# A change to a kernel

A Trainium2 kernel in raw Bass for eight cores. Each change is traced through the code before it is run; then its result is given, and at the end why.

## The inputs

From the reference program:

~~~python
kernel_name = 'mk_prb_d1_jaxref_1024_b75b6d'
def setup_inputs(seed: int = 0):
    np.random.seed(seed)
    _w = jnp.asarray
    def _L0_attn_setup():
        import jax, jax.numpy as jnp
        import numpy as np
        import math
        E = 1024
        H = 16
        D = 32
        DEPTH = 12
        LAMBDA_INIT = 0.8 - 0.6 * math.exp(-0.3 * DEPTH)
        B, T = (4, 1024)
        EPS = 1e-05
        key = jax.random.key(seed)
        ks = jax.random.split(key, 10)
        s = 0.02
        return {'x': jax.random.normal(ks[0], (B, T, E), jnp.float32), 'Wq': jax.random.normal(ks[1], (E, E), jnp.float32) * s, 'Wk': jax.random.normal(ks[2], (E, E), jnp.float32) * s, 'Wv': jax.random.normal(ks[3], (E, E), jnp.float32) * s, 'Wo': jax.random.normal(ks[4], (E, E), jnp.float32) * s, 'lambda_q1': jax.random.normal(ks[5], (D,), jnp.float32) * 0.1, 'lambda_k1': jax.random.normal(ks[6], (D,), jnp.float32) * 0.1, 'lambda_q2': jax.random.normal(ks[7], (D,), jnp.float32) * 0.1, 'lambda_k2': jax.random.normal(ks[8], (D,), jnp.float32) * 0.1, 'g': jnp.ones((2 * D,), jnp.float32)}
    _L0_attn_in = _L0_attn_setup()
    def _L0_ffn_setup():
        import jax, jax.numpy as jnp
        import numpy as np
        D_IN, D_HID = (1024, 4096)
        def _ternary(key, shape):
            return jax.random.randint(key, shape, -1, 2).astype(jnp.float32)
        def _tlin(x, w, s):
            return jnp.einsum('bsi,oi->bso', x, w) * s
        key = jax.random.key(seed)
        ks = jax.random.split(key, 12)
        inv = lambda fan: 1.0 / np.sqrt(fan).astype(np.float32)
        return {'x': jax.random.normal(ks[0], (4, 2048, D_IN), dtype=jnp.float32), 'w1_w': _ternary(ks[1], (D_HID, D_IN)), 'w1_s': jax.random.uniform(ks[2], (D_HID,), dtype=jnp.float32) * inv(D_IN), 'w2_w': _ternary(ks[3], (D_HID, D_IN)), 'w2_s': jax.random.uniform(ks[4], (D_HID,), dtype=jnp.float32) * inv(D_IN), 'h1_w': _ternary(ks[5], (D_HID, D_HID)), 'h1_s': jax.random.uniform(ks[6], (D_HID,), dtype=jnp.float32) * inv(D_HID), 'h2_w': _ternary(ks[7], (D_HID, D_HID)), 'h2_s': jax.random.uniform(ks[8], (D_HID,), dtype=jnp.float32) * inv(D_HID), 'w3_w': _ternary(ks[9], (D_IN, D_HID)), 'w3_s': jax.random.uniform(ks[10], (D_IN,), dtype=jnp.float32) * inv(D_HID)}
    _L0_ffn_in = _L0_ffn_setup()
    _d = {
        "L0_attn_x": _L0_attn_in["x"],
        "L0_attn_Wq": _L0_attn_in["Wq"],
        "L0_attn_Wk": _L0_attn_in["Wk"],
        "L0_attn_Wv": _L0_attn_in["Wv"],
        "L0_attn_Wo": _L0_attn_in["Wo"],
        "L0_attn_lambda_q1": _L0_attn_in["lambda_q1"],
        "L0_attn_lambda_k1": _L0_attn_in["lambda_k1"],
        "L0_attn_lambda_q2": _L0_attn_in["lambda_q2"],
        "L0_attn_lambda_k2": _L0_attn_in["lambda_k2"],
        "L0_attn_g": _L0_attn_in["g"],
        "L0_ffn_w1_w": _L0_ffn_in["w1_w"],
        "L0_ffn_w1_s": _L0_ffn_in["w1_s"],
        "L0_ffn_w2_w": _L0_ffn_in["w2_w"],
        "L0_ffn_w2_s": _L0_ffn_in["w2_s"],
        "L0_ffn_h1_w": _L0_ffn_in["h1_w"],
        "L0_ffn_h1_s": _L0_ffn_in["h1_s"],
        "L0_ffn_h2_w": _L0_ffn_in["h2_w"],
        "L0_ffn_h2_s": _L0_ffn_in["h2_s"],
        "L0_ffn_w3_w": _L0_ffn_in["w3_w"],
        "L0_ffn_w3_s": _L0_ffn_in["w3_s"],
    }
    _x0 = _d["L0_attn_x"]
    _d["L0_attn_x"] = jax.random.normal(jax.random.fold_in(jax.random.key(seed), 1), (4, 4096, 1024), dtype=_x0.dtype)
    del _x0
    return _d
~~~

## The kernel

This version passes the check below. Parts that the changes do not touch are left out, as marked.

~~~python
import math
import contextlib
import numpy as np
import concourse.bass as bass
import concourse.mybir as mybir
from concourse.bass_utils import run_bass_kernel_spmd
F32 = mybir.dt.float32
BF16 = mybir.dt.bfloat16
AF = mybir.ActivationFunctionType
OP = mybir.AluOpType
AX = mybir.AxisListType.X
SEQ, OWN, DM = 4096, 2048, 1024
NG = 8
NQC = 4
NST = 16
QT = 512
LAMBDA_INIT = 0.8 - 0.6 * math.exp(-0.3 * 12)
ONE_M_LI = 1.0 - LAMBDA_INIT
QK_SCALE = 32.0 ** -0.25
EPS = 1e-5
Z_SHIFT = 40
GELU_BATCH = 4
C_MM = 0.216
C_S = 0.43
C_AV = 0.54
C_EXP = 2.25
C_ADD = 2.29
C_V512 = 0.75
C_A512 = 0.63
C_GELU = 4.8
LAG = 0.2
AHEAD = 160
BEHIND = 16
TAIL_FILL = 64
class Sem:
    __slots__ = ("h", "n")
    def __init__(self, h):
        self.h = h
        self.n = 0
class Lane:
    def __init__(self, name, sem):
        self.name = name
        self.sem = sem
        self.q = []
        self.passed = {}
    def _waits(self, after):
        out = []
        for tok in after:
            if tok is None:
                continue
            s, v = tok
            if v <= 0 or self.passed.get(id(s), 0) >= v:
                continue
            self.passed[id(s)] = v
            out.append((s, v))
        return out
    def op(self, fn, after=(), mark=True):
        waits = self._waits(after)
        if mark:
            self.sem.n += 1
        self.q.append((waits, fn, (self.sem, 1) if mark else None))
        return (self.sem, self.sem.n) if mark else None
    def dma(self, fn, sem, after=()):
        waits = self._waits(after)
        sem.n += 16
        self.q.append((waits, fn, (sem, 16)))
        return (sem, sem.n)
    def hold(self, after):
        waits = self._waits(after)
        if waits:
            self.q.append((waits, None, None))
    def body(self):
        def run(eng):
            for waits, fn, inc in self.q:
                for s, v in waits:
                    eng.wait_ge(s.h, v)
                if fn is None:
                    continue
                ins = fn(eng)
                if inc is not None:
                    ins.then_inc(inc[0].h, inc[1])
        return run
class Ring:
    def __init__(self, aps, sems=None):
        self.aps = aps
        self.sems = sems
        self.free = [() for _ in aps]
        self.i = -1
    def take(self):
        self.i = (self.i + 1) % len(self.aps)
        return self.i, self.aps[self.i], self.free[self.i]
def build():
    nc = bass.Bass("TRN2", target_bir_lowering=False)
    D = nc.dram_tensor
    x_d = D("x", [SEQ, DM], F32, kind="ExternalInput").ap()
# ... lines 96 to 103 left out
    sc_d = D("scales", [128, 128], F32, kind="ExternalInput").ap()
    w3s_d = D("w3sb", [128, 1024], F32, kind="ExternalInput").ap()
    g_d = D("g128", [128, 1], F32, kind="ExternalInput").ap()
    lv_d = D("lamvec", [128, 128], F32, kind="ExternalInput").ap()
# ... lines 108 to 114 left out
    def sem(n):
        return Sem(stack.enter_context(nc.semaphore(n)))
    def sems(n, k):
        return [sem(f"{n}{i}") for i in range(k)]
    pe = Lane("tensor", sem("s_pe"))
    act = Lane("scalar", sem("s_act"))
    dve = Lane("vector", sem("s_dve"))
    pool = Lane("gpsimd", sem("s_pool"))
    sp = Lane("sync", sem("s_sp"))
    def A(n, s, d):
        return nc.alloc_sbuf_tensor(n, s, d).ap()
# ... lines 126 to 131 left out
    diag16 = A("diag16", [16, 16], F32)
    epsb = A("epsb", [128, 1], F32)
    zshb = A("zshb", [128, 1], F32)
    scl = A("scl", [128, 128], F32)
# ... lines 136 to 142 left out
    kmx = A("kmx", [16, 8], F32)
    qmx = A("qmx", [16, 4], F32)
    mx2 = A("mx2", [16, 4], F32)
    kbuf = [A(f"kb{i}", [128, 2048], BF16) for i in range(2)]
    vbuf = [A(f"vb{i}", [128, 2048], BF16) for i in range(2)]
    qbuf = [A(f"qb{i}", [128, 512], BF16) for i in range(2)]
    wbuf = [A(f"wb{i}", [128, 4096], BF16) for i in range(5)]
    bufX = A("bufX", [128, 16384], BF16)
    wring = Ring(wbuf, sems("s_w", 5))
    def fetch_w(src):
        i, ap, free = wring.take()
        tok = pool.dma(lambda e, d=ap, s=src: e.dma_start(d, s), wring.sems[i], free)
        wring.free[i] = ()
        return i, ap, tok
    def drop_w(i, tok):
        wring.free[i] = (tok,)
    s_c = sems("s_c", 4)
    chain = [None]
    def fill(fn):
        chain[0] = pool.op(fn, [chain[0]])
        return chain[0]
    fill(lambda e: e.memset(identb, 0.0))
    t_id = fill(lambda e: e.affine_select(
        out=identb, in_=identb, compare_op=OP.not_equal, fill=1.0, base=0,
        pattern=[[-1, 128]], channel_multiplier=1))
    t_epsb = fill(lambda e: e.memset(epsb, EPS))
    wv = [fetch_w(wv_d[0]), fetch_w(wv_d[1])]
    wk = [fetch_w(wk_d[0]), fetch_w(wk_d[1])]
    s_wq = sem("s_wq")
    t_wq = pool.dma(lambda e: e.dma_start(bufX[:, 0:8192], wq_d), s_wq)
    fill(lambda e: e.memset(band, 0.0))
    fill(lambda e: e.memset(band[0:64, 32:33], 1.0))
# ... lines 175 to 179 left out
    fill(lambda e: e.memset(ones16, 1.0))
    fill(lambda e: e.memset(zshb, Z_SHIFT * math.log(2.0)))
    fill(lambda e: e.memset(lamv, 1.0))
    fill(lambda e: e.memset(ident16, 0.0))
    t_const = fill(lambda e: e.affine_select(
        out=ident16, in_=ident16, compare_op=OP.not_equal, fill=1.0, base=0,
        pattern=[[-1, 16]], channel_multiplier=1))
    t_scl = pool.dma(lambda e: e.dma_start(scl, sc_d), s_c[0])
    t_g = pool.dma(lambda e: e.dma_start(g128, g_d), s_c[1])
    t_lv = pool.dma(lambda e: e.dma_start(lvs, lv_d), s_c[2])
    top = contextlib.ExitStack()
    xn_own = top.enter_context(nc.sbuf_tensor("xn_own", [128, 16384], BF16)).ap()
    ph1 = contextlib.ExitStack()
    def S1(n, s, d):
        return ph1.enter_context(nc.sbuf_tensor(n, s, d)).ap()
# ... lines 195 to 200 left out
    pstat = [ph1.enter_context(nc.psum_tensor(f"pstat{i}", [128, 512], F32)).ap()
             for i in range(2)]
    ptr = Ring([ph1.enter_context(nc.psum_tensor(f"ptr{i}", [128, 512], F32)).ap().bitcast(BF16)
                for i in range(2)])
    ppj = Ring([ph1.enter_context(nc.psum_tensor(f"ppj{i}", [128, 512], F32)).ap()
                for i in range(4)])
    def own_blk(b):
        return xn_own[:, 4096 * b:4096 * (b + 1)]
    blk_tok = [[None] * 4 for _ in range(8)]
    oth_free = [(), ()]
    tiles = {}
    def ln_load(j):
        i, xap, free = xt.take()
        tiles[j] = (i, xap, sp.dma(
            lambda e: e.dma_start(xap, x_d[128 * j:128 * (j + 1), :]), xt.sems[i], free))
    def ln_stats(j):
        i, xap, t_x = tiles[j]
        _, st, stfree = lnst.take()
        dve.op(lambda e: e.bn_stats(st[:, 0:6], xap[:, 0:512]), [t_x, *stfree])
        t1 = dve.op(lambda e: e.bn_stats(st[:, 6:12], xap[:, 512:1024]))
        t2 = dve.op(lambda e: e.bn_aggr(st[:, 12:14], st[:, 0:12]), [t1])
        t3 = act.op(lambda e: e.activation(st[:, 14:15], st[:, 13:14], AF.Ln, bias=epsb,
                                           scale=1.0), [t2, t_epsb])
        t4 = act.op(lambda e: e.activation(st[:, 15:16], st[:, 14:15], AF.Exp, scale=-0.5), [t3])
        tiles[j] = (i, xap, lnst.i, st, t4)
    def ln_norm(j):
        i, xap, si, st, t_rs = tiles[j]
        _, nb, nfree = xnb.take()
        t_n = dve.op(lambda e: e.tensor_scalar(nb, xap, st[:, 12:13], st[:, 15:16],
                                               OP.subtract, OP.mult), [t_rs, *nfree])
        xt.free[i] = (t_n,)
        lnst.free[si] = (t_n,)
        tiles[j] = (xnb.i, nb, t_n)
    def ln_turn(j):
        ni, nb, t_n = tiles.pop(j)
        b, tt = divmod(j, 4)
        pi, pt, pfree = ptr.take()
        for c in range(8):
            t_t = pe.op(lambda e, c=c: e.transpose(pt[:, 128 * c:128 * (c + 1)],
                                                   nb[:, 128 * c:128 * (c + 1)], identb),
                        [t_n, t_id, *pfree] if c == 0 else (), mark=(c == 7))
        xnb.free[ni] = (t_t,)
# ... lines 243 to 247 left out
        ptr.free[pi] = (t_e,)
        blk_tok[b][tt] = t_e
    def ln_steps():
        for j in range(-3, 32):
            if j + 3 < 32:
                ln_load(j + 3)
            if 0 <= j + 1 < 32:
                ln_norm(j + 1)
            if 0 <= j + 2 < 32:
                ln_stats(j + 2)
            if j >= 0:
                ln_turn(j)
                yield
# ... lines 261 to 264 left out
    def proj_block(b):
# ... lines 266 to 273 left out
        late = []
        def stage(kind):
            if kind not in st_tiles:
                i, ap, free = stg.take()
                st_tiles[kind] = (i, ap, free)
            return st_tiles[kind]
        def emit_stat(kind, g, sq_i, t_sq):
            p = pstat[0] if kind == "k" else pstat[1]
            sf = stat_free[0 if kind == "k" else 1]
            t = pe.op(lambda e: e.matmul(p, band[:, 32 - 2 * g:160 - 2 * g], sqb.aps[sq_i],
                                         start=(g == 0), stop=(g == 7)),
                      [t_sq, t_band, *(sf if g == 0 else ())])
            sqb.free[sq_i] = (t,)
            if g == 7:
                dst = kmx[:, b:b + 1] if kind == "k" else qmx[:, b:b + 1]
                t_r = dve.op(lambda e: e.reduce_max(dst, p[0:16, :], axis=AX), [t])
                stat_free[0 if kind == "k" else 1] = (t_r,)
                w_last["mx"] = t_r
        for n, (kind, a, dh) in enumerate(groups):
# ... lines 293 to 346 left out
    for _ in range(4):
# ... lines 348 to 350 left out
    for kind, ws in (("v", wv), ("k", wk)):
# ... lines 352 to 364 left out
    t2 = dve.op(lambda e: e.tensor_mul(lmt[:, 32:64], lvs[:, 64:96], lvs[:, 96:128]))
# ... lines 366 to 376 left out
    t0b = [ph2.enter_context(nc.sbuf_tensor(f"t0b{i}", [128, 1024], F32)).ap() for i in range(2)]
    astg = Ring([ph2.enter_context(nc.sbuf_tensor(f"astg{i}", [128, 1536], BF16)).ap()
                 for i in range(3)], sems("s_as", 3))
    pM = [ph2.enter_context(nc.psum_tensor(f"pM{i}", [128, 1024], F32)).ap() for i in range(4)]
# ... lines 381 to 402 left out
    def load_v(u):
        if u >= len(units):
            return
        v_tok[u] = sp.dma(lambda e: e.dma_start(vbuf[u % 2], v_s[units[u][1]]),
                          s_v[u % 2], [*stores, *v_free[u % 2]])
    load_kq(0)
    load_v(0)
    load_kq(1)
    load_v(1)
    w12 = None
    for ot in range(32):
        if ot % 2 == 0:
            w12 = fetch_w(w12_d[ot // 2])
        wo_ = 2048 * (ot % 2)
        wap, t_w = w12[1], w12[2]
        ai, ast, afree = astg.take()
        for hf in range(2):
            pu, pw = pM[2 * hf], pM[2 * hf + 1]
            for which, pp in ((0, pu), (1, pw)):
                for ic in range(8):
                    lhs = wap[:, wo_ + 1024 * which + 128 * ic:wo_ + 1024 * which + 128 * (ic + 1)]
                    for cc in range(2):
                        rhs = xn_own[:, 4096 * (2 * hf + cc) + 512 * ic:
                                     4096 * (2 * hf + cc) + 512 * (ic + 1)]
                        first = ic == 0 and cc == 0
                        last = ic == 7 and cc == 1
                        tk = pe.op(lambda e, pp=pp, lhs=lhs, rhs=rhs, ic=ic, cc=cc: e.matmul(
                            pp[:, 512 * cc:512 * (cc + 1)], lhs, rhs,
                            start=(ic == 0), stop=(ic == 7)),
                            [t_w, *pM_free[2 * hf + which]] if first else (), mark=last)
                if which == 0:
                    t_u = tk
            t_si = act.op(lambda e, pu=pu, hf=hf, ot=ot: e.activation(
                t0b[hf], pu, AF.Silu, scale=s1s[:, ot:ot + 1]), [t_u, t_scl, *t0_free[hf]])
            pM_free[2 * hf] = (t_si,)
            if hf == 0:
                dve.op(lambda e, pw=pw, ot=ot: e.scalar_tensor_tensor(
                    bufX[:, 512 * ot:512 * (ot + 1)], pw[:, 0:512], s2s[:, ot:ot + 1],
                    t0b[0][:, 0:512], OP.mult, OP.mult), [t_si, tk, t_scl, w_last["q"]])
                t_v = dve.op(lambda e, pw=pw, ot=ot, ast=ast: e.scalar_tensor_tensor(
                    ast[:, 0:512], pw[:, 512:1024], s2s[:, ot:ot + 1],
                    t0b[0][:, 512:1024], OP.mult, OP.mult), afree)
                a_tok[ot] = t_v
            else:
                t_v = dve.op(lambda e, pw=pw, ot=ot, ast=ast: e.scalar_tensor_tensor(
                    ast[:, 512:1536], pw, s2s[:, ot:ot + 1],
                    t0b[1], OP.mult, OP.mult), [t_si, tk])
            t0_free[hf] = (t_v,)
            pM_free[2 * hf + 1] = (t_v,)
        if ot % 2 == 1:
            drop_w(w12[0], tk)
        t_as = sp.dma(lambda e, ast=ast, ot=ot: e.dma_start(
            a_s[:, :, 512 * ot:512 * (ot + 1)].rearrange("c p t -> p c t"),
            ast.rearrange("p (c t) -> p c t", c=3)), astg.sems[ai], [t_v])
        astg.free[ai] = (t_as,)
        a_stores.append(t_as)
    t_w12 = tk
    ph2.close()
    top.close()
    ph3 = contextlib.ExitStack()
    def S3(n, s, d):
        return ph3.enter_context(nc.sbuf_tensor(n, s, d)).ap()
    bufY = S3("bufY", [128, 16384], BF16)
    cat = S3("cat", [128, NG * QT], BF16)
    gst = Ring([S3(f"gst{i}", [128, GELU_BATCH * 512], F32) for i in range(2)])
    eb = [S3(f"e{i}", [128, 2048], BF16) for i in range(4)]
# ... lines 469 to 472 left out
    cp = S3("cp", [128, 512], F32)
    rA = S3("rA", [128, 512], F32)
    rB = S3("rB", [128, 512], F32)
    csq = S3("csq", [128, 512], BF16)
    w3sb = S3("w3bc", [128, 1024], F32)
    xo = Ring([S3(f"xo{i}", [128, 512], F32) for i in range(4)], sems("s_xo", 4))
    ft = Ring([S3(f"ft{i}", [128, 512], F32) for i in range(2)], sems("s_ft", 2))
    s_x = sem("s_bx")
    psS = ph3.enter_context(nc.psum_tensor("psS", [128, 2560], F32)).ap()
    psA = ph3.enter_context(nc.psum_tensor("psA", [128, 512], F32)).ap()
    psF = [ph3.enter_context(nc.psum_tensor(f"psF{i}", [128, 512], F32)).ap() for i in range(2)]
    p2_done = [t_w12, *pM_free[0], *pM_free[1], *pM_free[2], *pM_free[3], *a_stores]
    act.hold(p2_done)
    dve.hold(p2_done)
    sp.hold(p2_done)
    t_w3s = sp.dma(lambda e: e.dma_start(w3sb, w3s_d), s_c[3])
    f_free = [tuple(pM_free[3]), tuple(pM_free[3])]
    fstate = {"cur": 1, "n": 0, "len": 0}
    def f_take(length):
        fstate["cur"] ^= 1
        fstate["n"] = 0
        fstate["len"] = length
        return fstate["cur"]
    now = {"pe": 0.0, "act": 0.0, "dve": 0.0}
    def adv(engine, took, *ready):
        now[engine] = max(now[engine], *ready) + took if ready else now[engine] + took
        return now[engine]
    cat_tok = {}
    wo_due = []
    f_store = {}
    def h_stage(src_d, src, dst, ssc, src_tok):
        dst_tok = [None] * 32
        held = []
        for ot in range(32):
            wi, wap, t_w = fetch_w(src_d[ot])
            b = f_take(32)
            pf = psF[b]
            for ic in range(32):
                tk = pe.op(lambda e, pf=pf, wap=wap, ic=ic: e.matmul(
                    pf, wap[:, 128 * ic:128 * (ic + 1)], src[:, 512 * ic:512 * (ic + 1)],
                    start=(ic == 0), stop=(ic == 31)),
                    [src_tok[ic], *((t_w, *f_free[b]) if ic == 0 else ())], mark=(ic == 31))
                t_f = adv("pe", C_MM)
                fstate["n"] += 1
                if ic < 31:
                    yield
            drop_w(wi, tk)
            if ot % GELU_BATCH == 0:
                gi, gap, gfree = gst.take()
            o = 512 * (ot % GELU_BATCH)
            t_e = dve.op(lambda e, gap=gap, o=o, pf=pf, ot=ot: e.tensor_scalar(
                gap[:, o:o + 512], pf, ssc[:, ot:ot + 1], None, OP.mult), [tk, *gfree])
            f_free[b] = (t_e,)
            t_f = adv("dve", C_V512, t_f)
            if ot % GELU_BATCH == GELU_BATCH - 1:
                o0 = 512 * (ot + 1 - GELU_BATCH)
                t_g_ = act.op(lambda e, gap=gap, o0=o0: e.activation(
                    dst[:, o0:o0 + 512 * GELU_BATCH], gap, AF.Gelu), [t_e])
                gst.free[gi] = (t_g_,)
                for k in range(GELU_BATCH):
                    dst_tok[ot - k] = t_g_
                adv("act", C_GELU, t_f)
            yield
            if ot % 4 == 3:
                yield from wo_maybe()
        last_pe[0] = tk
        return dst_tok
    last_pe = [None]
    def x_loader(srcs):
        queue = []
        def ahead():
            if srcs:
                src, t = srcs.pop(0)
                xi, xap, xfree = xo.take()
                queue.append((xi, xap, sp.dma(lambda e: e.dma_start(xap, src), xo.sems[xi],
                                              [*xfree, t])))
        def nxt():
            ahead()
            return queue.pop(0)
        ahead()
        ahead()
        return nxt
    def w3_stage(c, src, src_tok):
        x_next = x_loader([(x_d[512 * c + 128 * tt:512 * c + 128 * (tt + 1),
                                512 * dh:512 * (dh + 1)], None)
                           for dh in range(2) for tt in range(4)])
        for dh in range(2):
            ws = [fetch_w(w3_d[4 * dh + s]) for s in range(4)]
            for tt in range(4):
                r0 = 512 * c + 128 * tt
                xi, xap, t_x = x_next()
                b = f_take(32)
                pf = psF[b]
                for ic in range(32):
                    wsl = ws[ic // 8]
                    lastw = ic % 8 == 7 and (tt == 3 or ic == 31)
                    tk = pe.op(lambda e, pf=pf, wsl=wsl, ic=ic, tt=tt: e.matmul(
                        pf, src[:, 512 * ic + 128 * tt:512 * ic + 128 * (tt + 1)],
                        wsl[1][:, 512 * (ic % 8):512 * (ic % 8 + 1)],
                        start=(ic == 0), stop=(ic == 31)),
                        [src_tok[ic], wsl[2], *(f_free[b] if ic == 0 else ())], mark=lastw)
                    t_f = adv("pe", C_MM)
                    if lastw and tt == 3:
                        drop_w(wsl[0], tk)
                    fstate["n"] += 1
                    if ic < 31:
                        yield
                ti, tap, tfree = ft.take()
                t_a = dve.op(lambda e, tap=tap, pf=pf, dh=dh: e.tensor_mul(
                    tap, pf, w3sb[:, 512 * dh:512 * (dh + 1)]), [tk, t_w3s, *tfree])
                f_free[b] = (t_a,)
                t_b = dve.op(lambda e, tap=tap, xap=xap: e.tensor_add(tap, tap, xap), [t_a, t_x])
                adv("dve", 2 * C_V512, t_f)
                xo.free[xi] = (t_b,)
                t_s = sp.dma(lambda e, tap=tap, r0=r0, dh=dh: e.dma_start(
                    f_s[r0:r0 + 128, 512 * dh:512 * (dh + 1)], tap), ft.sems[ti], [t_b])
                ft.free[ti] = (t_s,)
                f_store[(c, tt, dh)] = t_s
                yield
                if tt == 3:
                    yield from wo_maybe()
        last_pe[0] = tk
    out_toks = []
    def wo_stage(c):
        x_next = x_loader([(f_s[512 * c + 128 * tt:512 * c + 128 * (tt + 1),
                                512 * dh:512 * (dh + 1)], f_store[(c, tt, dh)])
                           for dh in range(2) for tt in range(4)])
        for dh in range(2):
            wi, wap, t_w = fetch_w(wo_d[dh])
            for tt in range(4):
                r0 = 512 * c + 128 * tt
                xi, xap, t_x = x_next()
                b = f_take(8)
                pf = psF[b]
                for g in range(NG):
                    tk = pe.op(lambda e, pf=pf, wap=wap, g=g, tt=tt: e.matmul(
                        pf, cat[:, QT * g + 128 * tt:QT * g + 128 * (tt + 1)],
                        wap[:, 512 * g:512 * (g + 1)], start=(g == 0), stop=(g == 7)),
                        [cat_tok[(c, g)], *((t_w, *f_free[b]) if g == 0 else ())],
                        mark=(g == 7))
                    t_f = adv("pe", C_MM)
                    fstate["n"] += 1
                    if g < 7:
                        yield
                ti, tap, tfree = ft.take()
                t_o = dve.op(lambda e, tap=tap, pf=pf, xap=xap: e.tensor_add(tap, pf, xap),
                             [tk, t_x, *tfree])
                adv("dve", C_V512, t_f)
                f_free[b] = (t_o,)
                xo.free[xi] = (t_o,)
                t_s = sp.dma(lambda e, tap=tap, r0=r0, dh=dh: e.dma_start(
                    out_d[r0:r0 + 128, 512 * dh:512 * (dh + 1)], tap), ft.sems[ti], [t_o])
                ft.free[ti] = (t_s,)
                out_toks.append(t_s)
                yield
            drop_w(wi, tk)
        cat_free[0] = tk
    cat_free = [None]
    def wo_maybe():
        while wo_due and (wo_due[0], 3, 1) in f_store:
            yield from wo_stage(wo_due.pop(0))
    def ffn():
        a, b = bufX, bufY
        a1_tok = a_tok
        for c in range(NQC):
            a2_tok = yield from h_stage(h1_d, a, b, h1s, a1_tok)
            a3_tok = yield from h_stage(h2_d, b, a, h2s, a2_tok)
            if c + 1 < NQC:
                t_ld = sp.dma(lambda e, b=b, c=c: e.dma_start(b, a_s[c]), s_x, [last_pe[0]])
                a1_tok = [t_ld] * 32
            yield from w3_stage(c, a, a3_tok)
            a, b = b, a
        yield from wo_maybe()
    filler = ffn()
    def pump(n):
        for k in range(n):
            if next(filler, "end") == "end":
                return k
        return n
    steps = [(u, kt) for u in range(len(units)) for kt in range(NST)]
    e_free = [(), (), (), ()]
    s_tok, x_tok, x3_tok, add_tok, av_tok = {}, {}, {}, {}, {}
    t_s, t_x, t_x3, t_a = {}, {}, {}, {}
    av_free = [tuple(pM_free[2])]
    acc_prev = [None]
    accb_free = [()]
    def s_bank(i, h):
        return (4 * i + h) % 5
    def exp_parts(i):
        return ((0, 1), (1, 3), (3, 4)) if s_bank(i, 0) == 4 else ((0, 2), (2, 3), (3, 4))
    def emit_s(i):
        u, kt = steps[i]
        kb, qb = kbuf[u % 2], qbuf[u % 2]
        after = [k_tok[u], q_tok[u]]
        after += [x3_tok[i - 1]] if i else [*pM_free[0], *pM_free[1], *pM_free[2]]
        for h in range(4):
            o = 512 * s_bank(i, h)
            tk = pe.op(lambda e, h=h, o=o: e.matmul(
                psS[:, o:o + 512], kb[32 * h:32 * (h + 1), 128 * kt:128 * (kt + 1)],
                qb[32 * h:32 * (h + 1), :], start=True, stop=True,
                tile_position=(32 * h, 0)), after if h == 0 else (), mark=(h == 3))
        s_tok[i] = tk
        t_s[i] = adv("pe", C_S, t_x3.get(i - 1, 0) + LAG)
        if kt == NST - 1:
            k_free[u % 2] = (tk,)
            q_free[u % 2] = (tk,)
            load_kq(u + 2)
    def emit_exp(i):
        u, kt = steps[i]
        hd = units[u][1]
        ee = eb[i % 4]
        for lo, hi in exp_parts(i):
            o = 512 * s_bank(i, lo)
            tk = act.op(lambda e, lo=lo, hi=hi, o=o: e.activation(
                ee[:, 512 * lo:512 * hi], psS[:, o:o + 512 * (hi - lo)], AF.Exp,
                bias=biasb[:, hd:hd + 1]),
                [s_tok[i], t_bias, *e_free[i % 4]] if lo == 0 else ())
            if hi == 3:
                x3_tok[i] = tk
        x_tok[i] = tk
        t_x[i] = adv("act", C_EXP, t_s[i] + LAG, t_a.get(i - 4, 0) + LAG)
        t_x3[i] = t_x[i] - C_A512
    def emit_av(i):
        u, kt = steps[i]
        vb = vbuf[u % 2]
        ee = eb[i % 4]
        after = [x_tok[i], v_tok[u], *(av_free[0] if kt == 0 else ())]
        for h in range(4):
            r, m = divmod(h, 2)
            o = 64 * (kt + 16 * r)
            tk = pe.op(lambda e, h=h, m=m, r=r, o=o: e.matmul(
                psA[64 * m:64 * (m + 1), :], vb[:, o:o + 64], ee[:, 512 * h:512 * (h + 1)],
                start=(kt == 0 and r == 0), stop=(kt == NST - 1 and r == 1),
                tile_position=(0, 64 * m)),
                after if h == 0 else (), mark=(h == 3))
        av_tok[i] = tk
        adv("pe", C_AV, t_x[i])
        if kt == NST - 1:
            v_free[u % 2] = (tk,)
            load_v(u + 2)
            t_ev = dve.op(lambda e: e.tensor_copy(sA, psA), [tk, sA_free[0]])
            av_free[0] = (t_ev,)
            finish(u, add_tok[i], t_ev, max(t_a[i], adv("dve", C_V512, now["pe"])))
    def emit_add(i):
        kt = steps[i][1]
        ee = eb[i % 4]
        if kt == 0:
            return
        if kt == 1:
            tk = dve.op(lambda e: e.tensor_add(acc, eb[(i - 1) % 4], ee),
                        [x_tok[i], acc_prev[0]])
            add_tok[i - 1] = tk
        elif kt == NST - 1:
            tk = dve.op(lambda e: e.tensor_add(accb, acc, ee),
                        [x_tok[i], acc_prev[0], *accb_free[0]])
        else:
            tk = dve.op(lambda e: e.tensor_add(acc, acc, ee), [x_tok[i], acc_prev[0]])
        acc_prev[0] = tk
        add_tok[i] = tk
        t_a[i] = adv("dve", C_ADD, t_x[i])
    pending = []
    def aux_bank():
        return fstate["cur"] ^ 1
    sA_free = [None]
    cp_done = [None]
    rB_read = [None]
    csq_read = [None]
    def finish(u, t_acc, t_ev, ready):
        qc, hd = units[u]
        g, p = divmod(hd, 2)
        here, there = slice(64 * p, 64 * (p + 1)), slice(64 * (1 - p), 64 * (2 - p))
        def z():
            b = aux_bank()
            pf = psF[b]
            for h in range(4):
                r, m = divmod(h, 2)
                tk = pe.op(lambda e, h=h, m=m, r=r: e.matmul(
                    pf[64 * m:64 * (m + 1), :], ones64, accb[:, 512 * h:512 * (h + 1)],
                    start=(r == 0), stop=(r == 1), tile_position=(0, 64 * m)),
                    [t_acc, t_const, *f_free[b]] if h == 0 else (), mark=(h == 3))
            accb_free[0] = (tk,)
            t1 = act.op(lambda e: e.activation(rA, pf, AF.Ln, scale=2.0 ** Z_SHIFT), [tk])
            f_free[b] = (t1,)
            t2 = act.op(lambda e: e.activation(rB, rA, AF.Exp, bias=zshb, scale=-1.0),
                        [t1, rB_read[0]])
            m_r = adv("act", 2 * C_A512, adv("pe", 3 * C_MM) + LAG)
            pending.append((lambda: joined(t2), m_r))
        def joined(t2):
            t3 = dve.op(lambda e: e.scalar_tensor_tensor(
                sA, sA, lamv, rB, OP.mult, OP.mult), [t2, t_ev, t_lam])
            rB_read[0] = t3
            t4 = dve.op(lambda e: e.tensor_copy(sB[here, :], sA[there, :]), [t3])
            t5 = dve.op(lambda e: e.tensor_add(cp[here, :], sA[here, :], sB[here, :]),
                        [t4, cp_done[0]])
            sA_free[0] = t5
            m_d = adv("dve", 3 * C_V512)
            if p == 1:
                pending.append((lambda: square(t5), m_d))
        def square(t5):
            t_sq = act.op(lambda e: e.activation(csq, cp, AF.Square),
                          [t5, csq_read[0]])
            pending.append((lambda: ms(t_sq), adv("act", C_A512)))
        def ms(t_sq):
            b = aux_bank()
            pf = psF[b]
            tk = pe.op(lambda e: e.matmul(pf, halves, csq, start=True, stop=True),
                       [t_sq, *f_free[b]])
            csq_read[0] = tk
            t1 = act.op(lambda e: e.activation(rA, pf, AF.Ln, bias=epsb, scale=1.0 / 64), [tk])
            f_free[b] = (t1,)
            t2 = act.op(lambda e: e.activation(rB, rA, AF.Exp, scale=-0.5), [t1])
            m_r = adv("act", 2 * C_A512, adv("pe", C_MM) + LAG)
            pending.append((lambda: last(t2), m_r))
        def last(t2):
            cp_done[0] = dve.op(lambda e: e.scalar_tensor_tensor(
                cat[:, QT * g:QT * (g + 1)], cp, g128s, rB, OP.mult, OP.mult),
                [t2, t_gs, cat_free[0]])
            cat_tok[(qc, g)] = cp_done[0]
            rB_read[0] = cp_done[0]
            adv("dve", C_V512)
            if g == NG - 1:
                wo_due.append(qc)
        pending.append((z, ready + LAG))
    def take_pending(late=False):
        if pending and fstate["len"] == 32 and 8 <= fstate["n"] <= 26:
            fn, ready = pending[0]
            if late or now["pe"] >= ready:
                pending.pop(0)
                fn()
                return True
        return False
    n_fill = NQC * (1024 + 1024 + 256) + (NQC - 1) * 64
    rate = (n_fill - TAIL_FILL) / len(steps)
    done = 0.0
    emitted = 0
    emit_s(0)
    emit_exp(0)
    for i in range(len(steps) + 1):
        if i + 1 < len(steps):
            emit_s(i + 1)
        if i >= 1:
            emit_av(i - 1)
        if i + 1 < len(steps):
            if i >= 3:
                e_free[(i + 1) % 4] = (av_tok[i - 3], add_tok[i - 3])
            emit_exp(i + 1)
        if i < len(steps):
            emit_add(i)
        done += rate
        until = t_x3.get(i + 1, 0.0) + LAG
        spaced = 0
        while emitted < min(done + AHEAD, n_fill - TAIL_FILL) and (
                now["pe"] < until or emitted < done - BEHIND):
            if spaced <= 0 and take_pending():
                spaced = 3
            if not pump(1):
                break
            emitted += 1
            spaced -= 1
    while pending:
        took = take_pending(late=True)
        if not pump(4) and not took:
            pending.pop(0)[0]()
    while pump(1):
        pass
    for _ in wo_maybe():
        pass
    sp.hold(out_toks)
    with nc.Block() as block:
        block.sync(sp.body())
        block.tensor(pe.body())
        block.scalar(act.body())
        block.vector(dve.body())
        block.gpsimd(pool.body())
    ph3.close()
    stack.close()
    return nc
def host_layout(inputs):
    def W(a):
        return np.ascontiguousarray(np.asarray(a), dtype=np.float32)
    def f(n):
        return np.asarray(inputs["L0_" + n])
# ... lines 855 to 873 left out
    o["w3sb"] = W(np.tile(f("ffn_w3_s").reshape(1, 1024), (128, 1)))
    g = f("attn_g")
    o["g128"] = W(np.concatenate([g, g]).reshape(128, 1))
    o["lamvec"] = W(np.tile(np.concatenate([f("attn_lambda_q1"), f("attn_lambda_k1"),
# ... lines 878 to 880 left out
def kernel(**inputs):
# ... lines 882 to 885 left out
    for c in range(8):
# ... lines 887 to 891 left out
        m["x"] = xc
        in_maps.append(m)
    res = run_bass_kernel_spmd(nc, in_maps, core_ids=list(range(8)))
    out = np.empty((4, SEQ, DM), dtype=np.float32)
# ... lines 896 to 900 left out
~~~

## The check

Each version is built for the chip and then run in the instruction-level simulator with its race detector on. The run must end, and the outputs must be finite and agree with the reference within bounds. A version can fail by a data race, a semaphore race, a deadlock, NaN or inf, wrong values, a read of memory that it has not written, or a refusal by the build. The simulator fills memory that was never written with NaN and refuses most reads of bytes that still belong to an earlier tile.

## Change 1, to the kernel above

~~~diff
--- before.py
+++ after.py
@@ -487,6 +487,7 @@
     sp.hold(p2_done)
     t_w3s = sp.dma(lambda e: e.dma_start(w3sb, w3s_d), s_c[3])
     f_free = [tuple(pM_free[3]), tuple(pM_free[3])]
+    f_ready = [0.0, 0.0]
     fstate = {"cur": 1, "n": 0, "len": 0}
     def f_take(length):
         fstate["cur"] ^= 1
@@ -524,6 +525,7 @@
                 gap[:, o:o + 512], pf, ssc[:, ot:ot + 1], None, OP.mult), [tk, *gfree])
             f_free[b] = (t_e,)
             t_f = adv("dve", C_V512, t_f)
+            f_ready[b] = t_f
             if ot % GELU_BATCH == GELU_BATCH - 1:
                 o0 = 512 * (ot + 1 - GELU_BATCH)
                 t_g_ = act.op(lambda e, gap=gap, o0=o0: e.activation(
@@ -533,8 +535,6 @@
                     dst_tok[ot - k] = t_g_
                 adv("act", C_GELU, t_f)
             yield
-            if ot % 4 == 3:
-                yield from wo_maybe()
         last_pe[0] = tk
         return dst_tok
     last_pe = [None]
@@ -558,41 +558,50 @@
                            for dh in range(2) for tt in range(4)])
         for dh in range(2):
             ws = [fetch_w(w3_d[4 * dh + s]) for s in range(4)]
-            for tt in range(4):
-                r0 = 512 * c + 128 * tt
-                xi, xap, t_x = x_next()
-                b = f_take(32)
-                pf = psF[b]
-                for ic in range(32):
-                    wsl = ws[ic // 8]
+            def part(tt, b, s):
+                for ic in range(8 * s, 8 * s + 8):
                     lastw = ic % 8 == 7 and (tt == 3 or ic == 31)
-                    tk = pe.op(lambda e, pf=pf, wsl=wsl, ic=ic, tt=tt: e.matmul(
-                        pf, src[:, 512 * ic + 128 * tt:512 * ic + 128 * (tt + 1)],
-                        wsl[1][:, 512 * (ic % 8):512 * (ic % 8 + 1)],
+                    tk = pe.op(lambda e, ic=ic: e.matmul(
+                        psF[b], src[:, 512 * ic + 128 * tt:512 * ic + 128 * (tt + 1)],
+                        ws[s][1][:, 512 * (ic % 8):512 * (ic % 8 + 1)],
                         start=(ic == 0), stop=(ic == 31)),
-                        [src_tok[ic], wsl[2], *(f_free[b] if ic == 0 else ())], mark=lastw)
-                    t_f = adv("pe", C_MM)
+                        [src_tok[ic], ws[s][2], *(f_free[b] if ic == 0 else ())], mark=lastw)
+                    adv("pe", C_MM)
                     if lastw and tt == 3:
-                        drop_w(wsl[0], tk)
+                        drop_w(ws[s][0], tk)
                     fstate["n"] += 1
                     if ic < 31:
                         yield
+                return tk
+            def store(tt, b, tk):
+                r0 = 512 * c + 128 * tt
+                xi, xap, t_x = x_next()
                 ti, tap, tfree = ft.take()
-                t_a = dve.op(lambda e, tap=tap, pf=pf, dh=dh: e.tensor_mul(
-                    tap, pf, w3sb[:, 512 * dh:512 * (dh + 1)]), [tk, t_w3s, *tfree])
+                t_a = dve.op(lambda e: e.tensor_mul(
+                    tap, psF[b], w3sb[:, 512 * dh:512 * (dh + 1)]), [tk, t_w3s, *tfree])
                 f_free[b] = (t_a,)
-                t_b = dve.op(lambda e, tap=tap, xap=xap: e.tensor_add(tap, tap, xap), [t_a, t_x])
-                adv("dve", 2 * C_V512, t_f)
+                t_b = dve.op(lambda e: e.tensor_add(tap, tap, xap), [t_a, t_x])
+                f_ready[b] = adv("dve", 2 * C_V512, now["pe"])
                 xo.free[xi] = (t_b,)
-                t_s = sp.dma(lambda e, tap=tap, r0=r0, dh=dh: e.dma_start(
+                t_s = sp.dma(lambda e: e.dma_start(
                     f_s[r0:r0 + 128, 512 * dh:512 * (dh + 1)], tap), ft.sems[ti], [t_b])
                 ft.free[ti] = (t_s,)
                 f_store[(c, tt, dh)] = t_s
+            for tt in range(2):
+                b = f_take(32)
+                for s in range(4):
+                    tk = yield from part(tt, b, s)
+                store(tt, b, tk)
                 yield
-                if tt == 3:
-                    yield from wo_maybe()
+            bs = {2: f_take(64), 3: f_take(64)}
+            for tt, s in ((2, 0), (3, 0), (2, 1), (3, 1), (2, 2), (2, 3), (3, 2), (3, 3)):
+                tk = yield from part(tt, bs[tt], s)
+                if s == 3:
+                    store(tt, bs[tt], tk)
+                    yield
         last_pe[0] = tk
     out_toks = []
+    wo_ready = []
     def wo_stage(c):
         x_next = x_loader([(f_s[512 * c + 128 * tt:512 * c + 128 * (tt + 1),
                                 512 * dh:512 * (dh + 1)], f_store[(c, tt, dh)])
@@ -601,36 +610,30 @@
             wi, wap, t_w = fetch_w(wo_d[dh])
             for tt in range(4):
                 r0 = 512 * c + 128 * tt
-                xi, xap, t_x = x_next()
-                b = f_take(8)
-                pf = psF[b]
+                b = aux_bank()
                 for g in range(NG):
-                    tk = pe.op(lambda e, pf=pf, wap=wap, g=g, tt=tt: e.matmul(
-                        pf, cat[:, QT * g + 128 * tt:QT * g + 128 * (tt + 1)],
+                    tk = pe.op(lambda e, b=b, wap=wap, g=g, tt=tt: e.matmul(
+                        psF[b], cat[:, QT * g + 128 * tt:QT * g + 128 * (tt + 1)],
                         wap[:, 512 * g:512 * (g + 1)], start=(g == 0), stop=(g == 7)),
                         [cat_tok[(c, g)], *((t_w, *f_free[b]) if g == 0 else ())],
                         mark=(g == 7))
-                    t_f = adv("pe", C_MM)
-                    fstate["n"] += 1
-                    if g < 7:
-                        yield
+                    adv("pe", C_MM)
+                xi, xap, t_x = x_next()
                 ti, tap, tfree = ft.take()
-                t_o = dve.op(lambda e, tap=tap, pf=pf, xap=xap: e.tensor_add(tap, pf, xap),
+                t_o = dve.op(lambda e, tap=tap, b=b, xap=xap: e.tensor_add(tap, psF[b], xap),
                              [tk, t_x, *tfree])
-                adv("dve", C_V512, t_f)
+                f_ready[b] = adv("dve", C_V512, now["pe"])
                 f_free[b] = (t_o,)
                 xo.free[xi] = (t_o,)
                 t_s = sp.dma(lambda e, tap=tap, r0=r0, dh=dh: e.dma_start(
                     out_d[r0:r0 + 128, 512 * dh:512 * (dh + 1)], tap), ft.sems[ti], [t_o])
                 ft.free[ti] = (t_s,)
                 out_toks.append(t_s)
+                if tt == 3:
+                    drop_w(wi, tk)
+                    cat_free[0] = tk
                 yield
-            drop_w(wi, tk)
-        cat_free[0] = tk
     cat_free = [None]
-    def wo_maybe():
-        while wo_due and (wo_due[0], 3, 1) in f_store:
-            yield from wo_stage(wo_due.pop(0))
     def ffn():
         a, b = bufX, bufY
         a1_tok = a_tok
@@ -642,7 +645,6 @@
                 a1_tok = [t_ld] * 32
             yield from w3_stage(c, a, a3_tok)
             a, b = b, a
-        yield from wo_maybe()
     filler = ffn()
     def pump(n):
         for k in range(n):
@@ -753,6 +755,7 @@
             accb_free[0] = (tk,)
             t1 = act.op(lambda e: e.activation(rA, pf, AF.Ln, scale=2.0 ** Z_SHIFT), [tk])
             f_free[b] = (t1,)
+            f_ready[b] = max(now["act"], now["pe"] + 1.0) + C_A512
             t2 = act.op(lambda e: e.activation(rB, rA, AF.Exp, bias=zshb, scale=-1.0),
                         [t1, rB_read[0]])
             m_r = adv("act", 2 * C_A512, adv("pe", 3 * C_MM) + LAG)
@@ -780,10 +783,14 @@
             csq_read[0] = tk
             t1 = act.op(lambda e: e.activation(rA, pf, AF.Ln, bias=epsb, scale=1.0 / 64), [tk])
             f_free[b] = (t1,)
+            f_ready[b] = max(now["act"], now["pe"] + 0.6) + C_A512
             t2 = act.op(lambda e: e.activation(rB, rA, AF.Exp, scale=-0.5), [t1])
             m_r = adv("act", 2 * C_A512, adv("pe", C_MM) + LAG)
             pending.append((lambda: last(t2), m_r))
         def last(t2):
+            while g == 0 and wo_due:
+                if not take_wo():
+                    pump(1)
             cp_done[0] = dve.op(lambda e: e.scalar_tensor_tensor(
                 cat[:, QT * g:QT * (g + 1)], cp, g128s, rB, OP.mult, OP.mult),
                 [t2, t_gs, cat_free[0]])
@@ -794,13 +801,28 @@
                 wo_due.append(qc)
         pending.append((z, ready + LAG))
     def take_pending(late=False):
-        if pending and fstate["len"] == 32 and 8 <= fstate["n"] <= 26:
+        n = fstate["n"]
+        if pending and fstate["len"] == 32 and 2 <= n <= 28:
+            left = (32 - n) * 0.28
             fn, ready = pending[0]
-            if late or now["pe"] >= ready:
+            if late or (now["pe"] >= max(ready, f_ready[aux_bank()]) and
+                        max(now["act"] - now["pe"], 0.8) + 0.8 <= left):
                 pending.pop(0)
                 fn()
                 return True
         return False
+    wo_run = [None]
+    def take_wo():
+        if wo_run[0] is None and wo_due and (wo_due[0], 3, 1) in f_store:
+            wo_run[0] = wo_stage(wo_due[0])
+        if wo_run[0] and fstate["len"] == 32 and 2 <= fstate["n"] <= 20 and (
+                now["pe"] >= f_ready[aux_bank()]):
+            if next(wo_run[0], "end") == "end":
+                wo_run[0] = None
+                wo_due.pop(0)
+                return 0
+            return 8
+        return 0
     n_fill = NQC * (1024 + 1024 + 256) + (NQC - 1) * 64
     rate = (n_fill - TAIL_FILL) / len(steps)
     done = 0.0
@@ -825,6 +847,10 @@
                 now["pe"] < until or emitted < done - BEHIND):
             if spaced <= 0 and take_pending():
                 spaced = 3
+            got = take_wo()
+            if got:
+                emitted += got
+                continue
             if not pump(1):
                 break
             emitted += 1
@@ -835,8 +861,8 @@
             pending.pop(0)[0]()
     while pump(1):
         pass
-    for _ in wo_maybe():
-        pass
+    for b in wo_stage(wo_due[0]):
+        fstate["cur"] ^= 1
     sp.hold(out_toks)
     with nc.Block() as block:
         block.sync(sp.body())
~~~

### Trace

1. The diff, hunk by hunk.
- `f_ready` is added: two modelled times, one per `psF` bank. No instruction.
- `h_stage` records `f_ready[b]` and loses `yield from wo_maybe()`.
- `w3_stage`: the matmuls move to nested `part(tt, b, s)` and the evacuation to nested `store(tt, b, tk)`. tt=0 and 1 run as `f_take(32)` groups; tt=2 and 3 interleave under two `f_take(64)`. Touched: `psF`, `wbuf`, `ft`, `xo`, `f_s`.
- `wo_stage`: 8 matmuls at once into `psF[aux_bank()]`, one yield per tile; `wo_maybe` is removed.
- `z` and `ms` set `f_ready`. `last` drains `wo_due` when `g == 0`.
- `take_pending` has a window of 2..28 with a time test. `take_wo` and `wo_run` are new. The main loop calls `take_wo`, and the tail runs `wo_stage(wo_due[0])`.

2. Banks in `part`. Suppose tt=0 takes bank 0, so tt=1 takes 1. Then `bs = {2: 0, 3: 1}`. While the length is 64, `take_pending` and `take_wo` both require `fstate["len"] == 32`, so no auxiliary work enters. Bank 0 gets `start` at tt=2 ic=0 and `stop` at ic=31. Bank 1 gets the same for tt=3. These are different banks, so the two open groups do not clear each other's written bits. Each first matmul waits on `f_free[b]`. The next `f_take(32)` yields bank 0, whose `f_free[0]` is the `t_a` of tt=2. Bank ownership closes.

3. Auxiliary use. With len 32 and n between 2 and 28 the filler group is open in `cur`, and the auxiliary work goes to `cur ^ 1`. `z`, `ms` and `wo_stage` each wait on `f_free[b]` and replace it with their own reader's token. The following filler group reads that token at its ic=0. During the yield after `store`, n is 32, which is outside both windows. This closes.

4. When do the lambdas run? `pe.op` only appends `(waits, fn, ...)` to `self.q`. The `fn(eng)` calls happen in `body()` under `nc.Block()`, after every generator has ended. Any name that a lambda does not bind by default or own as a per-call local is therefore read at its final value. The old code bound `wsl=wsl` and `dh=dh`. Which names are now unbound?
- In `part`: `lambda e, ic=ic: e.matmul(psF[b], src[... tt ...], ws[s][1][...])`. `b`, `s` and `tt` are parameters of that `part` call and are safe. `src` is a parameter of that `w3_stage` call and is never reassigned, so it is safe. `ws` is a local of `w3_stage`, reassigned by `ws = [fetch_w(w3_d[4 * dh + s]) ...]` on each dh.
- In `store`: `tap`, `xap`, `r0` and `b` are per-call and safe. `dh` is the loop variable of `w3_stage`, whose final value is 1.

5. `ws` by numbers, c=0. Let dh=0 fetch slots i, i+1, i+2, i+3 of the five-slot ring, with w3[0..3]. Wo for c=0 cannot fetch in between, since it needs `(0, 3, 1) in f_store`. Then dh=1 fetches slots i+4, i, i+1, i+2 with w3[4..7]. At emission the dh=0 matmuls use the second list: s=0 reads slot i+4, s=1 slot i, s=2 slot i+1, s=3 slot i+2. Their waits were built eagerly from `ws[s][2]` of the first list, so they name the semaphores of slots i, i+1, i+2, i+3.

6. Who writes slot i+4, and is it ordered with those reads? Before w3, the slot held h2 weight ot=31, freed by `drop_w(wi, tk)` on the last h2 matmul. The pool DMA for w3[4] waits only for that token. The first dh=0 matmul of w3 comes after the last h2 matmul on the tensor queue, and it waits on slot i's semaphore and on the Gelu token `a3_tok[0]`. Neither covers the DMA into slot i+4. The DMA waits for nothing in dh=0 either. Pool issue order places it after the fetches of slots i..i+3, but the Trainium skill's page on DMA says that only the full completion semaphore shows that data has landed. The matmul read of slot i+4 and the DMA write of it are thus unordered: a data race, present on every schedule.

7. A second instance. w3[5] goes to slot i after `drop_w(ws[0][0], tk)`, marked at tt=3, s=0, ic=7. Later dh=0 matmuls with s=1 (tt=3, then none of tt=2, since (2,1) follows (3,0)) read slot i by the late name. Correction: (2,1) and (3,1) both follow (3,0), so both read slot i with no order against that DMA. The waits on slot i+1's semaphore do not help. Another race.

8. `dh` in `store`. For dh=0, `w3sb[:, 512 * dh:...]` uses columns 512..1023, and the DMA writes `f_s[r0:r0 + 128, 512:1024]`. dh=1 writes the same half. No instruction writes `f_s[:, 0:512]`. Do the two writes of the upper half race? The dh=1 store waits on `t_b`, whose DVE chain waited on `tfree` two stores back, so the repeats at distance four are ordered. The `x_loader` source list in `wo_stage` is evaluated eagerly, so dh=0 loads `f_s[..., 0:512]`, memory never written. That would show only in wo, after the w3 stage of c=0.

9. Other deferred names. In `wo_stage`, `b=b`, `wap=wap`, `g=g`, `tt=tt`, `r0=r0` and `dh=dh` are bound. In `ahead`, `xap` and `src` are local to each call. `z` and `ms` are local. No further late binding.

10. The loop `while g == 0 and wo_due`. For qc=1 it needs the w3 stage of c=0 to be complete; otherwise `pump(1)` advances the filler. For qc=3, g=0 the filler still has the last quarter to emit, so len returns to 32 and `take_wo` progresses. `cat` is overwritten only after `cat_free[0]`, set at tt==3 of dh=1. The tail then finds `wo_due[0]` equal to 3, and `fstate["cur"] ^= 1` alternates banks. No hang is seen.

11. Operands: the shapes and engines of the matmuls, the `tensor_mul` and the `tensor_add` are unchanged. The wrong slots have the same shape, so the build has no visible reason to refuse.

12. Weighing. Three faults follow from the two unbound names: the unordered access to `wbuf` (w3, c=0, dh=0), wrong weights for dh=0, and an unwritten half of `f_s` read later by wo. The `wbuf` race is met first and depends on no timing, because no wait joins the DMA and the matmul. The forecast is a data race, with NaN from `f_s` as the next failure if the race went unreported.

Verdict before the run: it fails with a data race (chance of passing: 2 in 100).

### Result

The version failed with a data race.

~~~text
RaceCondition: Single-core race (core 0)
WRITE(wb3) without proper synchronization with prior op READ(wb3) which is PE instruction #7588, but this WRITE is only synchronized with PE instructions through #7587. The current op is SDMA packets on SWDGE queue 0 (qPoolDynamic) engines 0,1,2,3,4,5,6,7,8,9,10,11,12,13,14,15 (#92 on engine 0).
Prior Instruction I-9351 :  PE Matmult out=[dt.float32@psF0_set:[[512, 128], [1, 512]]] in=[dt.bfloat16@wb3_set:[[4096, 128], [1, 512]], dt.bfloat16@bufX_set:[[16384, 128], [1, 128]]] start_tensor_calc=True stop_tensor_calc=False tile_size=(128, 128) tile_position=(0, 0) 
Current Instruction I-36281 :  PL DMACopy out=[dt.bfloat16@wb3_set:[[4096, 128], [1, 4096]]] in=[dt.float32@w3m_set+2097152:[[4096, 128], [1, 4096]]] queue=qPoolDynamic mode=Copy oob_is_err=True cce_op=AluOpType.bypass single_packet=False ant_dge_precooked=False  update:S[s_w3]+=16
~~~

## Trying a fix

Steps 4 to 6 found this fault. `w3m_set+2097152` is `w3_d[4]`, so slot i+4 is `wb3`; the read, PE #7588 on `bufX`, is the first w3 matmul, led there by the late `ws`. Step 8's late `dh` is mended too.

~~~diff
--- before.py
+++ after.py
@@ -562,7 +562,7 @@
                 for ic in range(8 * s, 8 * s + 8):
                     lastw = ic % 8 == 7 and (tt == 3 or ic == 31)
-                    tk = pe.op(lambda e, ic=ic: e.matmul(
+                    tk = pe.op(lambda e, ic=ic, wap=ws[s][1]: e.matmul(
                         psF[b], src[:, 512 * ic + 128 * tt:512 * ic + 128 * (tt + 1)],
-                        ws[s][1][:, 512 * (ic % 8):512 * (ic % 8 + 1)],
+                        wap[:, 512 * (ic % 8):512 * (ic % 8 + 1)],
                         start=(ic == 0), stop=(ic == 31)),
                         [src_tok[ic], ws[s][2], *(f_free[b] if ic == 0 else ())], mark=lastw)
@@ -578,5 +578,5 @@
                 xi, xap, t_x = x_next()
                 ti, tap, tfree = ft.take()
-                t_a = dve.op(lambda e: e.tensor_mul(
+                t_a = dve.op(lambda e, dh=dh: e.tensor_mul(
                     tap, psF[b], w3sb[:, 512 * dh:512 * (dh + 1)]), [tk, t_w3s, *tfree])
                 f_free[b] = (t_a,)
@@ -584,5 +584,5 @@
                 f_ready[b] = adv("dve", 2 * C_V512, now["pe"])
                 xo.free[xi] = (t_b,)
-                t_s = sp.dma(lambda e: e.dma_start(
+                t_s = sp.dma(lambda e, dh=dh: e.dma_start(
                     f_s[r0:r0 + 128, 512 * dh:512 * (dh + 1)], tap), ft.sems[ti], [t_b])
                 ft.free[ti] = (t_s,)
~~~

Each matmul now reads the slot whose semaphore it waits on, and each half of `f_s` is written. No instruction, wait or byte is added. The remaining risk was hidden by the first fault: a Wo weight stays undropped over four tiles, and five filler fetches in that span would reuse its slot. One tile or more should fit in each 32-matmul group, so that is unlikely. Wo and w3 should not overlap on `xo`, since the Wo of chunks 0 to 2 falls in the next h1 and that of chunk 3 runs in the tail, after the filler has ended. Chance of passing: 84 in 100.

The patched version failed with a data race.

~~~text
RaceCondition: Single-core race (core 0)
WRITE(rA) without proper synchronization with prior op READ(rA) which is Activation instruction #1052, but this WRITE is only synchronized with Activation instructions through #1051.
Prior Instruction I-26823 : ACT Activation out=[dt.float32@rB_set:[[512, 128], [1, 512]]] in=[dt.float32@rA_set:[[512, 128], [1, 512]], 0, -0.5, 0] func=ActivationFunctionType.Exp  update:S[s_act]++1
Current Instruction I-26830 : ACT Activation out=[dt.float32@rA_set:[[512, 128], [1, 512]]] in=[dt.float32@psF1_set:[[512, 128], [1, 512]], 0, 1099511627776, 0] func=ActivationFunctionType.Ln  update:S[s_act]++1
~~~

### A second try, on top of the first

The first fault is gone; one it hid now shows. The prior op, ACT #1052, is the `Exp` of `ms`, reading `rA`; the current op is the `Ln` of a later `z` (scale 2**40), covered through #1051. That `Ln` waits only on `tk`, whose `t_acc` and `f_free[b]` need not cover an `Exp` queued after the last scores' `Exp`. The change's time test lets `ms` slip to the next unit's end. Readers of `rA` need a token. A slipped chain also puts `z` ahead of `last`, which reads `rB`, or leaves `sA` and `accb` unread past their next write; draining `pending` before the `accb` add closes these. Likewise a Wo slot must not be retaken by the fifth `h_stage` fetch before its `drop_w`.

~~~diff
--- before.py
+++ after.py
@@ -506,4 +506,6 @@
         held = []
         for ot in range(32):
+            while wo_hold[0] == (wring.i + 1) % len(wbuf):
+                next(wo_run[0])
             wi, wap, t_w = fetch_w(src_d[ot])
             b = f_take(32)
@@ -609,4 +611,5 @@
         for dh in range(2):
             wi, wap, t_w = fetch_w(wo_d[dh])
+            wo_hold[0] = wi
             for tt in range(4):
                 r0 = 512 * c + 128 * tt
@@ -633,4 +636,5 @@
                     drop_w(wi, tk)
                     cat_free[0] = tk
+                    wo_hold[0] = None
                 yield
     cat_free = [None]
@@ -738,4 +742,5 @@
     sA_free = [None]
     cp_done = [None]
+    rA_read = [None]
     rB_read = [None]
     csq_read = [None]
@@ -754,9 +759,11 @@
                     [t_acc, t_const, *f_free[b]] if h == 0 else (), mark=(h == 3))
             accb_free[0] = (tk,)
-            t1 = act.op(lambda e: e.activation(rA, pf, AF.Ln, scale=2.0 ** Z_SHIFT), [tk])
+            t1 = act.op(lambda e: e.activation(rA, pf, AF.Ln, scale=2.0 ** Z_SHIFT),
+                        [tk, rA_read[0]])
             f_free[b] = (t1,)
             f_ready[b] = max(now["act"], now["pe"] + 1.0) + C_A512
             t2 = act.op(lambda e: e.activation(rB, rA, AF.Exp, bias=zshb, scale=-1.0),
                         [t1, rB_read[0]])
+            rA_read[0] = t2
             m_r = adv("act", 2 * C_A512, adv("pe", 3 * C_MM) + LAG)
             pending.append((lambda: joined(t2), m_r))
@@ -782,8 +789,10 @@
                        [t_sq, *f_free[b]])
             csq_read[0] = tk
-            t1 = act.op(lambda e: e.activation(rA, pf, AF.Ln, bias=epsb, scale=1.0 / 64), [tk])
+            t1 = act.op(lambda e: e.activation(rA, pf, AF.Ln, bias=epsb, scale=1.0 / 64),
+                        [tk, rA_read[0]])
             f_free[b] = (t1,)
             f_ready[b] = max(now["act"], now["pe"] + 0.6) + C_A512
             t2 = act.op(lambda e: e.activation(rB, rA, AF.Exp, scale=-0.5), [t1])
+            rA_read[0] = t2
             m_r = adv("act", 2 * C_A512, adv("pe", C_MM) + LAG)
             pending.append((lambda: last(t2), m_r))
@@ -813,4 +822,5 @@
         return False
     wo_run = [None]
+    wo_hold = [None]
     def take_wo():
         if wo_run[0] is None and wo_due and (wo_due[0], 3, 1) in f_store:
@@ -840,4 +850,10 @@
             emit_exp(i + 1)
         if i < len(steps):
+            while pending and steps[i][1] == NST - 1:
+                if not take_pending(late=True):
+                    if pump(1):
+                        emitted += 1
+                    else:
+                        pending.pop(0)[0]()
             emit_add(i)
         done += rate
~~~

Every write of `rA` now waits for its last reader, and each unit's chain is queued whole before the next unit rewrites `accb`, `sA` or `rB`. Added waits name only operations queued earlier, so no cycle forms. The forced Wo tile runs between filler groups, when both `psF` banks are closed and guarded by `f_free`. The remaining risk is an ordering of this kind in lines left out, or one elsewhere that loose pacing exposes. Chance of passing: 82 in 100.

The patched version passed the check.

The patch cures the `ws`, `dh` and `rA` faults; the patched version was not run on a chip. The drain and the `wo_hold` guard were not tested alone, so neither is proven needed. The messages do not print when `ms` was queued, so its slip to "the next unit's end" is inferred. The drain also orders the reported pair: `last` waits for the `Exp` of `ms` and is queued on the vector lane before the `accb` add that the next `z` waits for. The run therefore does not show which of the drain and the `rA_read` tokens was enough. The drain bypasses the change's time test before each unit's last add. The fetches of `w3_stage` and its use of `xo` have no guard against an open `wo_stage`.

## Why change 1 failed

`pe.op` only queues its lambda, and `fn(eng)` runs in `body()` after all generators have ended. That a free name is read at its last value comes from the code. Before the change `wsl=wsl` and `dh=dh` protected these lines; a repair has to bind both at each call.

A chip would be harmed: nothing orders the DMA with the read, and dh=0 uses the wrong weights on any schedule.

The second fault has its own rule. At every write, a buffer that several steps of a deferred chain share needs an order after its last reader, the same engine's included. That reader's token gives it, and so does another wait that covers the reader at any pace. `rA` had none: it was ordered only through unrelated tokens, as long as `pending` kept its pace.

The trace in hindsight. The forecast was right, by the real cause. Steps 4 to 6 decided it; step 6 names the pair in the message.

One phrase in step 7 is false: "then none of tt=2, since (2,1) follows (3,0)". Both (2,1) and (3,1) come after (3,0) and read slot i, as its next sentence says.

Step 8's late `dh` follows from the code but was not run to its NaN. The race on slot i in step 7 is likewise not run. The patched version has neither.

The trace missed the race on `rA`. Step 3 closed the auxiliary work on the banks of `psF` alone and did not ask what the new pacing of `take_pending` does to the buffers that the chain reuses. Step 10's claim of no hang fits the patched version, which ended, but its drain and guard differ from the code that step 10 read.

To carry over. Where a change moves queued lambdas into a nested function inside a loop and drops their default arguments, list each free name and check whether the loop reassigns it before the lambdas run. Compare the slot read then with the slot whose wait was recorded at once. Where it also changes when deferred steps are queued, check that each write of a buffer that they share is ordered after its last reader at any pace, by that reader's token or by a wait or an explicit drain that always covers it.
